# A change to a kernel

A Trainium2 kernel in raw Bass. Each change is traced through the code before it is run; then its result is given, and at the end why.

## The inputs

From the reference program:

~~~python
kernel_name = 'mk_seq_postln_d1_jaxref_r8_7f67aa'
~~~

The reference program's inputs, by name, type and shape:

~~~text
L0_attn_X: float32 [1, 1024, 256]
L0_attn_W_in: float32 [768, 256]
L0_attn_b_in: float32 [768]
L0_attn_W_out: float32 [256, 256]
L0_attn_b_out: float32 [256]
L0_ffn_gate_w: float32 [256, 8]
L0_ffn_fc1_w: float32 [8, 256, 256]
L0_ffn_fc1_b: float32 [8, 256]
L0_ffn_fc2_w: float32 [8, 256, 256]
L0_ffn_fc2_b: float32 [8, 256]
L0_ffn_alpha: float32 [8]
~~~

## The kernel

This version passes the check below.

~~~python
from contextlib import ExitStack
import numpy as np
import concourse.bass as bass
from concourse import mybir
ALU = mybir.AluOpType
ACT = mybir.ActivationFunctionType
AX_X = mybir.AxisListType.X
F32 = mybir.dt.float32
F32R = mybir.dt.float32r
P = 128
ROPE_THETA = 10000.0
LN_EPS = 1e-5
NORM_FLOOR = 1e-12
BIAS_LOW = 32
MASKED = -3.0e38
WARM_LOADS = 16
WARM_NORM = 5
def layer_kernel(nc, x_tok, x_t, w_kv_t, w_q_t, w_out_t, b_rows, rope_tok, rope_t,
                 columns, expert_w, fc2_b, out):
    _, T, D = x_tok.shape
    S = T * P
    KD = D // P
    E = expert_w.shape[0]
    ROT = 2 * rope_tok.shape[-1]
    HALF = rope_tok.shape[-1]
    NH = S // 512
    TPH = T // NH
    BIAS_ROWS = BIAS_LOW + 2 * E
    assert (D, KD, NH, E, T) == (256, 2, 2, 8, 8)
    with ExitStack() as ctx:
        def sb(name, shape, dt=F32):
            return ctx.enter_context(nc.sbuf_tensor(name, shape, dt))
        def sem(name):
            return ctx.enter_context(nc.semaphore(name))
        ps = ctx.enter_context(nc.psum_tensor("ps", [P, 8, 512], F32))
        xT = sb("xT", [P, KD, S])
        wkv = sb("wkv", [P, KD, 2 * D])
        wq = sb("wq", [P, KD, D + ROT])
        wout = sb("wout", [P, KD, D])
        brow = sb("brow", [P, 3 * D])
        bkv, bout = brow[:, 0:2 * D], brow[:, 2 * D:3 * D]
        rtok = sb("rtok", [P, 2, T, HALF])
        rT = sb("rT", [P, 2, S])
        wraw = sb("wraw", [P, 2, 4 * D])
        cols = sb("cols", [P, columns.shape[1]])
        bq = cols[:, 0:3]
        gw = cols[:, 3:3 + KD * E].rearrange("p (k e) -> p k e", k=KD)
        b1 = cols[:, 3 + KD * E:3 + 2 * KD * E].rearrange("p (e k) -> p e k", k=KD)
        alp = cols[:, 3 + 2 * KD * E:3 + 2 * KD * E + E]
        order = cols[:, 3 + 2 * KD * E + E:3 + 2 * KD * E + 2 * E]
        b1_now = sb("b1_now", [P, 2, KD])
        b2 = sb("b2", [BIAS_ROWS, D])
        fT_hi = sb("fT_hi", [P, KD, S], F32R)
        fT_lo = sb("fT_lo", [P, KD, S], F32R)
        wkv_hi = sb("wkv_hi", [P, KD, 2 * D], F32R)
        wkv_lo = sb("wkv_lo", [P, KD, 2 * D], F32R)
        wq_hi = sb("wq_hi", [P, KD, D + ROT], F32R)
        wq_lo = sb("wq_lo", [P, KD, D + ROT], F32R)
        kv = sb("kv", [P, T, 2 * D])
        ksq = sb("ksq", [P, T])
        knorm = sb("knorm", [P, T])
        kfloor = sb("kfloor", [P, T])
        krec = sb("krec", [P, T])
        acol = sb("acol", [P, KD])
        wo_hi = sb("wo_hi", [P, KD, D], F32R)
        wo_lo = sb("wo_lo", [P, KD, D], F32R)
        qa = sb("qa", [P, NH, 512])
        qb = sb("qb", [P, NH, 512])
        qT = sb("qT", [P, KD, S])
        gT_hi = sb("gT_hi", [P, KD, S], F32R)
        gT_lo = sb("gT_lo", [P, KD, S], F32R)
        z = sb("z", [P, T, D])
        acc = sb("acc", [P, T, D])
        x1 = sb("x1", [P, T, D])
        rot_a, rot_b = (x1[:, i * T // 2:(i + 1) * T // 2, :].rearrange("p t (u r) -> p (t u) r", r=ROT)
                        for i in range(2))
        stats = sb("stats", [P, T, 6])
        mv = sb("mv", [P, T, 2])
        sd = sb("sd", [P, T])
        sd_unused = sb("sd_unused", [P, 1])
        rstd = sb("rstd", [P, T])
        shift = sb("shift", [P, T])
        ident = sb("ident", [P, P])
        eps = sb("eps", [P, 1])
        zero = sb("zero", [P, 1])
        gpad = sb("gpad", [P, KD, P], F32R)
        lgT = sb("lgT", [2 * E, S])
        lgp = sb("lgp", [P, T, 2 * E])
        lg = sb("lg", [P, T, E])
        lg2 = sb("lg2", [P, T, E])
        hit = sb("hit", [P, T, E])
        sel = sb("sel", [P, 2, T, E])
        top = sb("top", [P, 2, T])
        which = sb("which", [P, 2, T])
        gap = sb("gap", [P, T])
        th = sb("th", [P, T])
        wt = sb("wt", [P, 2, T])
        comb = sb("comb", [P, T, E])
        comb_p = sb("comb_p", [P, T, 2 * BIAS_LOW])
        combT = sb("combT", [BIAS_ROWS, S], F32R)
        b2_parts = sb("b2_parts", [BIAS_ROWS, D], F32R)
        w_hi = sb("w_hi", [P, 2, 4 * D], F32R)
        w_lo = sb("w_lo", [P, 2, 4 * D], F32R)
        h = kv[:, 0:2 * NH, :]
        gE_hi, gE_lo = wkv_hi, wkv_lo
        scaled = x1[:, T - 2:T, :]
        l_wq, l_wout, l_brow, l_rtok, l_rT, l_cols, l_b2, l_x = (
            sem(f"l_{n}") for n in "wq wout brow rtok rT cols b2 x".split())
        l_wkv = [sem(f"l_wkv{k}") for k in range(KD)]
        l_xT = [sem(f"l_xT{c}") for c in range(4)]
        l_exp = [sem(f"l_exp{slot}") for slot in range(2)]
        stored = sem("stored")
        wkv_hi_ok, wkv_lo_ok, xT_hi_ok, xT_lo_ok, wq_hi_ok, wq_lo_ok = (
            sem(n) for n in "wkv_hi_ok wkv_lo_ok xT_hi_ok xT_lo_ok wq_hi_ok wq_lo_ok".split())
        kv_mm, kv_ok, rot_parts, rot_ok, vrot_parts, vrot_ok, kv_prod, ksq_ok, knorm_ok, kfloor_ok, krec_ok = (
            sem(n) for n in "kv_mm kv_ok rot_parts rot_ok vrot_parts vrot_ok kv_prod ksq_ok knorm_ok kfloor_ok krec_ok".split())
        q_mm, qab_ok, q_rot_ok, q_pass_ok, q_hi_ok, q_rot_lo_ok, q_pass_lo_ok = (
            sem(n) for n in "q_mm qab_ok q_rot_ok q_pass_ok q_hi_ok q_rot_lo_ok q_pass_lo_ok".split())
        a_mm, acol_ok, wo_hi_ok, wo_lo_ok = (sem(n) for n in "a_mm acol_ok wo_hi_ok wo_lo_ok".split())
        o_mm, res_dbl, res_ok, z_ok, stats_ok, mv_ok, sd_ok, rstd_ok, shift_ok, x1_ok, x1T_mm, x1_hi_ok, x1_lo_ok = (
            sem(n) for n in "o_mm res_dbl res_ok z_ok stats_ok mv_ok sd_ok rstd_ok shift_ok x1_ok x1T_mm x1_hi_ok x1_lo_ok".split())
        ident0, ident_ok, gpad0, comb_p0, gate_hi_ok, gate_ok, b2_hi_ok, b2_ok = (
            sem(n) for n in "ident0 ident_ok gpad0 comb_p0 gate_hi_ok gate_ok b2_hi_ok b2_ok".split())
        lg_mm, lgT_ok, lgp_mm, lgp_ok, route, gap_ok, th_ok, comb_p_ok, combT_mm, combT_ok, bias_mm, bias_ok = (
            sem(n) for n in "lg_mm lgT_ok lgp_mm lgp_ok route gap_ok th_ok comb_p_ok combT_mm combT_ok bias_mm bias_ok".split())
        const_ok, b1_ok, w_part, w1_ok, w2_ok, h_ok, g_hi_ok, g_lo_ok, y_mm, y_ok = (
            sem(n) for n in "const_ok b1_ok w_part w1_ok w2_ok h_ok g_hi_ok g_lo_ok y_mm y_ok".split())
        fc1_mm = [sem(f"fc1_mm{n}") for n in range(NH)]
        stats2_ok, mv2_ok, sd2_ok, rstd2_ok, shift2_ok, out_ok, out_dve_ok, y_scaled, last_sum = (
            sem(n) for n in "stats2_ok mv2_ok sd2_ok rstd2_ok shift2_ok out_ok out_dve_ok y_scaled last_sum".split())
        def raw(part):
            return part.bitcast(F32)
        def half(n):
            return slice(n * 512, (n + 1) * 512)
        def tile(t):
            return slice(t * P, (t + 1) * P)
        POOL_ROTATES = ((0, 2), (2, 3), (4, 6), (6, 7))
        DVE_ROTATES = (3, 7)
        def pairs(ap):
            return ap.rearrange("p t (i c) -> p t i c", c=2)
        def rotary_product(t0, t1, part, c):
            tiles = slice(t0, t1)
            return (pairs((rot_a, rot_b)[part][:, tiles, :])[:, :, :, c],
                    pairs(kv[:, tiles, 0:ROT])[:, :, :, c if part == 0 else 1 - c], rtok[:, part, tiles, :])
        def rotary_sum(t0, t1, c):
            tiles = slice(t0, t1)
            return (pairs(kv[:, tiles, 0:ROT])[:, :, :, c], pairs(rot_a[:, tiles, :])[:, :, :, c],
                    pairs(rot_b[:, tiles, :])[:, :, :, c])
        X1T_BANK = (2, 3, 0, 2, 4, 5, 6, 7)
        BIAS_BANK = (0, 1, 6, 7)
        def g_parts(e, n, m):
            if e is LAST and n == 1:
                return gE_hi[:, m, :], gE_lo[:, m, :]
            return gT_hi[:, m, half(n)], gT_lo[:, m, half(n)]
        LAST = E - 1
        MADE = ((LAST - 1, 0), (LAST - 1, 1), (LAST - 1, 2), (LAST, 0), (LAST, 1), (LAST - 1, 3), (LAST, 2), (LAST, 3))
        TAKEN = tuple(p for p in MADE if p != (LAST - 1, 3))
        def made(e, j):
            return 4 * (E - 2) + MADE.index((e, j)) + 1 if isinstance(e, int) and e >= LAST - 1 else e * 4 + (j + 1)
        def taken(e, j):
            return 4 * (E - 2) + TAKEN.index((e, j)) + 1 if isinstance(e, int) and e >= LAST - 1 else e * 4 + (j + 1)
        block = ctx.enter_context(nc.Block())
        @block.sync
        def _(sp):
            def load_x_t(c):
                part = slice(c * 256, (c + 1) * 256)
                sp.dma_start(xT[:, :, part], x_t[:, :, part]).then_inc(l_xT[c], 16)
            sp.dma_start(wkv[:, 0, :], w_kv_t[:, 0, :]).then_inc(l_wkv[0], 16)
            load_x_t(0)
            sp.dma_start(wkv[:, 1, :], w_kv_t[:, 1, :]).then_inc(l_wkv[1], 16)
            load_x_t(1)
            sp.dma_start(brow[:], b_rows.partition_broadcast(P)).then_inc(l_brow, 16)
            load_x_t(2)
            load_x_t(3)
            sp.dma_start(rtok[:], rope_tok).then_inc(l_rtok, 16)
            sp.dma_start(wq[:], w_q_t).then_inc(l_wq, 16)
            sp.dma_start(acc[:], x_tok).then_inc(l_x, 16)
            sp.dma_start(cols[:], columns).then_inc(l_cols, 16)
            sp.dma_start(rT[:], rope_t).then_inc(l_rT, 16)
            sp.dma_start(wout[:], w_out_t).then_inc(l_wout, 16)
            sp.dma_start(b2[:], fc2_b).then_inc(l_b2, 16)
            for e in range(2):
                sp.dma_start(wraw[:, e, :], expert_w[e]).then_inc(l_exp[e], 16)
            with sp.Fori(1, E // 2) as pair:
                for slot in range(2):
                    sp.wait_ge(w2_ok, pair * 2 + (slot - 1))
                    sp.dma_start(wraw[:, slot, :], expert_w[bass.ds(pair * 2 + slot, 1)].squeeze(0))\
                      .then_inc(l_exp[slot], 16)
            for j in range(T // 2):
                if j < T // 2 - 1:
                    sp.wait_ge(out_ok, 2 * j + 2)
                else:
                    sp.wait_ge(out_dve_ok, 2)
                sp.dma_start(out[2 * j * P:(2 * j + 2) * P, :].rearrange("(t p) d -> p t d", p=P),
                             z[:, 2 * j:2 * j + 2, :]).then_inc(stored, 16)
            sp.wait_ge(stored, 16 * (T // 2))
        @block.gpsimd
        def _(pool):
            g = nc.gpsimd
            g.memset(ident[:], 0.0).then_inc(ident0, 1)
            g.memset(zero[:], 0.0).then_inc(const_ok, 1)
            g.memset(eps[:], LN_EPS).then_inc(const_ok, 1)
            g.memset(raw(gpad[:]), 0.0).then_inc(gpad0, 1)
            g.memset(comb_p[:], 0.0).then_inc(comb_p0, 1)
            pool.wait_ge(ident0, 1)
            g.affine_select(out=ident[:], in_=ident[:], compare_op=ALU.not_equal, fill=1.0, base=0,
                            pattern=[[-1, P]], channel_multiplier=1).then_inc(ident_ok, 1)
            pool.wait_ge(l_rtok, 16)
            for i, (t0, t1) in enumerate(POOL_ROTATES):
                pool.wait_ge(kv_ok, t1)
                for c in range(2):
                    g.tensor_tensor(*rotary_product(t0, t1, 0, c), ALU.mult)
                    g.tensor_tensor(*rotary_product(t0, t1, 1, c), ALU.mult).then_inc(rot_parts, 1)
                pool.wait_ge(rot_parts, 2 * i + 2)
                pool.wait_ge(ksq_ok, t1)
                g.tensor_tensor(*rotary_sum(t0, t1, 0), ALU.subtract)
                g.tensor_tensor(*rotary_sum(t0, t1, 1), ALU.add).then_inc(rot_ok, 1)
            pool.wait_ge(l_brow, 16)
            for n in range(NH):
                pool.wait_ge(res_dbl, n + 1)
                four = slice(n * TPH, (n + 1) * TPH)
                g.tensor_tensor(acc[:, four, :], acc[:, four, :], bout.unsqueeze(1).to_broadcast([P, TPH, D]),
                                ALU.add).then_inc(res_ok, 1)
            for n in range(NH):
                pool.wait_ge(q_hi_ok, 2 * n + 1)
                g.tensor_tensor(gT_lo[:, 1, half(n)], qT[:, 1, half(n)], raw(gT_hi[:, 1, half(n)]),
                                ALU.subtract).then_inc(q_pass_lo_ok, 1)
            pool.wait_ge(l_cols, 16)
            pool.wait_ge(gpad0, 1)
            g.tensor_copy(gpad[:, :, 0:E], gw).then_inc(gate_hi_ok, 1)
            pool.wait_ge(l_b2, 16)
            g.tensor_copy(b2_parts[:], b2[:]).then_inc(b2_hi_ok, 1)
            pool.wait_ge(gate_hi_ok, 1)
            g.tensor_tensor(gpad[:, :, E:2 * E], gw, raw(gpad[:, :, 0:E]), ALU.subtract).then_inc(gate_ok, 1)
            pool.wait_ge(b2_hi_ok, 1)
            pool.wait_ge(gate_ok, 1)
            low_rows = slice(BIAS_LOW, BIAS_ROWS)
            g.tensor_tensor(b2_parts[low_rows, :], b2[low_rows, :], raw(b2_parts[low_rows, :]),
                            ALU.subtract).then_inc(b2_ok, 1)
            def split(slot, part, n_parts, ok):
                cols = slice(part * 2 * D, (part + 1) * 2 * D)
                src = wraw[:, slot, cols]
                g.tensor_tensor(w_hi[:, slot, cols], src, zero[:].to_broadcast([P, 2 * D]),
                                ALU.add).then_inc(w_part, 1)
                pool.wait_ge(w_part, n_parts)
                g.tensor_tensor(w_lo[:, slot, cols], src, raw(w_hi[:, slot, cols]), ALU.subtract).then_inc(ok, 1)
            pool.wait_ge(b2_ok, 1)
            pool.wait_ge(const_ok, 1)
            for e in range(2):
                pool.wait_ge(l_exp[e], 16)
                split(e, 0, 2 * e + 1, w1_ok)
                split(e, 1, 2 * e + 2, w2_ok)
            with pool.Fori(1, E // 2) as pair:
                e0 = pair * 2
                for slot in range(2):
                    pool.wait_ge(l_exp[slot], pair * 16 + 16)
                    pool.wait_ge(fc1_mm[1], e0 * 2 + (2 * slot - 2))
                    split(slot, 0, e0 * 2 + (2 * slot + 1), w1_ok)
                    pool.wait_ge(y_mm, e0 * 4 + (4 * slot - 4))
                    split(slot, 1, e0 * 2 + (2 * slot + 2), w2_ok)
            pool.wait_ge(y_ok, taken(LAST - 2, 3))
            for i in range(2):
                pool.wait_ge(y_scaled, i + 1)
                g.tensor_tensor(acc[:, T - 2 + i, :], acc[:, T - 2 + i, :], scaled[:, i, :],
                                ALU.add).then_inc(last_sum, 1)
        @block.scalar
        def _(act):
            a = nc.scalar
            def x_high(c):
                part = slice(c * 256, (c + 1) * 256)
                act.wait_ge(l_xT[c], 16)
                a.copy(fT_hi[:, :, part], xT[:, :, part]).then_inc(xT_hi_ok, 1)
            for k in range(KD):
                act.wait_ge(l_wkv[k], 16)
                a.copy(wkv_hi[:, k, :], wkv[:, k, :]).then_inc(wkv_hi_ok, 1)
                x_high(k)
            x_high(2)
            x_high(3)
            act.wait_ge(l_wq, 16)
            a.copy(wq_hi[:], wq[:]).then_inc(wq_hi_ok, 1)
            for t in range(T):
                act.wait_ge(kv_ok, t + 1)
                a.activation(gT_lo[:, t // TPH, (t % TPH) * D:(t % TPH + 1) * D], kv[:, t, 0:D], ACT.Square,
                             accum_out=ksq[:, t:t + 1]).then_inc(ksq_ok, 1)
                if t % TPH == TPH - 1:
                    act.wait_ge(ksq_ok, t + 1)
                    q4 = slice(t - TPH + 1, t + 1)
                    a.activation(knorm[:, q4], ksq[:, q4], ACT.Sqrt).then_inc(knorm_ok, 1)
                if t in (3, 5):
                    if t == 3:
                        act.wait_ge(l_x, 16)
                    four = slice((t - 3) // 2 * TPH, ((t - 3) // 2 + 1) * TPH)
                    a.mul(acc[:, four, :], acc[:, four, :], 2.0).then_inc(res_dbl, 1)
            act.wait_ge(l_cols, 16)
            for n in range(NH):
                act.wait_ge(q_mm, 3 * n + 3)
                a.activation(qT[:, 1, half(n)], ps[:, (6, 1)[n], :], ACT.Identity,
                             bias=bq[:, 1:2]).then_inc(q_pass_ok, 1)
                act.wait_ge(q_pass_ok, n + 1)
                a.copy(gT_hi[:, 1, half(n)], qT[:, 1, half(n)]).then_inc(q_hi_ok, 1)
                act.wait_ge(q_rot_ok, n + 1)
                a.copy(gT_hi[:, 0, half(n)], qT[:, 0, half(n)]).then_inc(q_hi_ok, 1)
            def root(j):
                act.wait_ge(mv_ok, 2 * j + 2)
                a.activation(sd[:, 2 * j:2 * j + 2], mv[:, 2 * j:2 * j + 2, 1], ACT.Sqrt,
                             bias=eps[:]).then_inc(sd_ok, 1)
            def x1_high(t):
                act.wait_ge(x1T_mm, t + 1)
                a.copy(fT_hi[:, :, tile(t)], ps[:, X1T_BANK[t], 0:D].rearrange("p (k c) -> p k c", k=KD))\
                 .then_inc(x1_hi_ok, 1)
            act.wait_ge(const_ok, 2)
            def normalise(j, src, dst, shifts, done):
                act.wait_ge(shifts, j + 1)
                for t in (2 * j, 2 * j + 1):
                    a.activation(dst[:, t, :], src[:, t, :], ACT.Identity, scale=rstd[:, t:t + 1],
                                 bias=shift[:, t:t + 1]).then_inc(done, 1)
            root(0)
            normalise(0, z, x1, shift_ok, x1_ok)
            for j in range(1, T // 2):
                root(j)
                if j < T // 2 - 1:
                    x1_high(2 * j - 2)
                    x1_high(2 * j - 1)
                normalise(j, z, x1, shift_ok, x1_ok)
            def gelu(e, n, m, bias):
                i = 2 * n + m
                act.wait_ge(fc1_mm[n], e * 2 + (m + 1))
                if not isinstance(e, int) or e > 0:
                    act.wait_ge(g_lo_ok, e * 4 + (i - 3))
                a.activation(h[:, i, :], ps[:, i, :], ACT.Gelu, bias=bias[:, m:m + 1]).then_inc(h_ok, 1)
                act.wait_ge(h_ok, e * 4 + (i + 1))
                a.copy(g_parts(e, n, m)[0], h[:, i, :]).then_inc(g_hi_ok, 1)
            for t in range(4, T):
                x1_high(t)
            gelu(0, 0, 0, b1[:, 0, :])
            gelu(0, 0, 1, b1[:, 0, :])
            for n in range(NH):
                act.wait_ge(lg_mm, n + 1)
                a.copy(lgT[:, half(n)], ps[0:2 * E, 4 + n, :]).then_inc(lgT_ok, 1)
            gelu(0, 1, 0, b1[:, 0, :])
            act.wait_ge(lgp_mm, 1)
            a.copy(lgp[:], ps[:, 6, 0:T * 2 * E].rearrange("p (t c) -> p t c", t=T)).then_inc(lgp_ok, 1)
            gelu(0, 1, 1, b1[:, 0, :])
            act.wait_ge(gap_ok, 1)
            a.activation(th[:], gap[:], ACT.Tanh, scale=0.5).then_inc(th_ok, 1)
            for n in range(NH):
                for m in range(KD):
                    gelu(1, n, m, b1[:, 1, :])
            for c in range(2):
                act.wait_ge(combT_mm, c + 1)
                a.copy(combT[:, half(c)], ps[0:BIAS_ROWS, 6 + c, :]).then_inc(combT_ok, 1)
            with act.Fori(1, E // 2 - 1) as pair:
                e0 = pair * 2
                a.copy(b1_now[:], b1[:, bass.ds(e0, 2), :]).then_inc(b1_ok, 1)
                act.wait_ge(b1_ok, pair)
                for slot in range(2):
                    for n in range(NH):
                        for m in range(KD):
                            gelu(e0 + slot, n, m, b1_now[:, slot, :])
            for e in (LAST - 1, LAST):
                for n in range(NH):
                    for m in range(KD):
                        gelu(e, n, m, b1[:, e, :])
            a.activation(sd_unused[:], eps[:], ACT.Sqrt)
            act.wait_ge(y_mm, made(LAST - 1, 3))
            for i in range(2):
                a.activation(scaled[:, i, :], ps[:, 7, i * D:(i + 1) * D], ACT.Copy,
                             scale=comb[:, T - 2 + i, LAST - 1:LAST]).then_inc(y_scaled, 1)
            def root2(j):
                act.wait_ge(mv2_ok, 2 * j + 2)
                a.activation(sd[:, 2 * j:2 * j + 2], mv[:, 2 * j:2 * j + 2, 1], ACT.Sqrt,
                             bias=eps[:]).then_inc(sd2_ok, 1)
            root2(0)
            normalise(0, acc, z, shift2_ok, out_ok)
            root2(1)
            root2(2)
            normalise(1, acc, z, shift2_ok, out_ok)
            root2(3)
            normalise(2, acc, z, shift2_ok, out_ok)
        @block.vector
        def _(dve):
            v = nc.vector
            def kv_low(k):
                dve.wait_ge(wkv_hi_ok, k + 1)
                v.tensor_tensor(wkv_lo[:, k, :], wkv[:, k, :], raw(wkv_hi[:, k, :]),
                                ALU.subtract).then_inc(wkv_lo_ok, 1)
            def x_low(c):
                part = slice(c * 256, (c + 1) * 256)
                dve.wait_ge(xT_hi_ok, c + 1)
                v.tensor_tensor(fT_lo[:, :, part], xT[:, :, part], raw(fT_hi[:, :, part]),
                                ALU.subtract).then_inc(xT_lo_ok, 1)
            def kv_out(t):
                dve.wait_ge(kv_mm, t + 1)
                v.tensor_tensor(kv[:, t, :], ps[:, t % 4, :], bkv, ALU.add).then_inc(kv_ok, 1)
            def rotate(t):
                i = DVE_ROTATES.index(t)
                dve.wait_ge(kv_ok, t + 1)
                for c in range(2):
                    v.tensor_tensor(*rotary_product(t, t + 1, 0, c), ALU.mult)
                    v.tensor_tensor(*rotary_product(t, t + 1, 1, c), ALU.mult).then_inc(vrot_parts, 1)
                dve.wait_ge(vrot_parts, 2 * i + 2)
                dve.wait_ge(ksq_ok, t + 1)
                v.tensor_tensor(*rotary_sum(t, t + 1, 0), ALU.subtract)
                v.tensor_tensor(*rotary_sum(t, t + 1, 1), ALU.add).then_inc(vrot_ok, 1)
            def kv_product(t):
                if t in DVE_ROTATES:
                    dve.wait_ge(vrot_ok, DVE_ROTATES.index(t) + 1)
                else:
                    dve.wait_ge(rot_ok, [t < t1 for _, t1 in POOL_ROTATES].index(True) + 1)
                v.tensor_tensor(z[:, t, :], kv[:, t, 0:D], kv[:, t, D:2 * D], ALU.mult).then_inc(kv_prod, 1)
            def k_reciprocal(n):
                q4 = slice(n * TPH, (n + 1) * TPH)
                dve.wait_ge(knorm_ok, n + 1)
                v.tensor_scalar(kfloor[:, q4], knorm[:, q4], NORM_FLOOR, None, ALU.max).then_inc(kfloor_ok, 1)
                dve.wait_ge(kfloor_ok, n + 1)
                v.reciprocal(krec[:, q4], kfloor[:, q4]).then_inc(krec_ok, 1)
            kv_low(0)
            x_low(0)
            kv_low(1)
            x_low(1)
            dve.wait_ge(l_brow, 16)
            kv_out(0)
            x_low(2)
            kv_out(1)
            x_low(3)
            kv_out(2)
            kv_out(3)
            dve.wait_ge(l_rtok, 16)
            rotate(3)
            kv_out(4)
            dve.wait_ge(wq_hi_ok, 1)
            v.tensor_tensor(wq_lo[:], wq[:], raw(wq_hi[:]), ALU.subtract).then_inc(wq_lo_ok, 1)
            kv_product(0)
            kv_out(5)
            kv_product(1)
            kv_product(2)
            kv_out(6)
            kv_product(3)
            k_reciprocal(0)
            kv_out(7)
            rotate(7)
            k_reciprocal(1)
            for t in range(4, T):
                kv_product(t)
            def q_rotate(n):
                dve.wait_ge(q_mm, 3 * n + 1)
                v.scalar_tensor_tensor(out=qa[:, n, :], in0=ps[:, (4, 7)[n], :], scalar=bq[:, 0:1],
                                       in1=rT[:, 0, half(n)], op0=ALU.add, op1=ALU.mult).then_inc(qab_ok, 1)
                dve.wait_ge(q_mm, 3 * n + 2)
                v.scalar_tensor_tensor(out=qb[:, n, :], in0=ps[:, (5, 0)[n], :], scalar=bq[:, 2:3],
                                       in1=rT[:, 1, half(n)], op0=ALU.add, op1=ALU.mult).then_inc(qab_ok, 1)
                dve.wait_ge(qab_ok, 2 * n + 2)
                v.tensor_tensor(qT[:, 0, half(n)], qa[:, n, :], qb[:, n, :], ALU.add).then_inc(q_rot_ok, 1)
            def q_low(n):
                dve.wait_ge(q_hi_ok, 2 * n + 2)
                v.tensor_tensor(gT_lo[:, 0, half(n)], qT[:, 0, half(n)], raw(gT_hi[:, 0, half(n)]),
                                ALU.subtract).then_inc(q_rot_lo_ok, 1)
            dve.wait_ge(l_cols, 16)
            dve.wait_ge(l_rT, 16)
            q_rotate(0)
            q_low(0)
            dve.wait_ge(a_mm, 1)
            v.tensor_copy(acol[:], ps[:, 2:4, 0]).then_inc(acol_ok, 1)
            dve.wait_ge(l_wout, 16)
            dve.wait_ge(acol_ok, 1)
            for k in range(KD):
                v.tensor_scalar(wo_hi[:, k, :], wout[:, k, :], acol[:, k:k + 1], None,
                                ALU.mult).then_inc(wo_hi_ok, 1)
            for k in range(KD):
                dve.wait_ge(wo_hi_ok, k + 1)
                v.scalar_tensor_tensor(out=wo_lo[:, k, :], in0=wout[:, k, :], scalar=acol[:, k:k + 1],
                                       in1=raw(wo_hi[:, k, :]), op0=ALU.mult,
                                       op1=ALU.subtract).then_inc(wo_lo_ok, 1)
            q_rotate(1)
            def first_sum(j):
                for t in (2 * j, 2 * j + 1):
                    dve.wait_ge(o_mm, t + 1)
                    v.tensor_tensor(z[:, t, :], ps[:, 4 + t % 4, 0:D], acc[:, t, :], ALU.add).then_inc(z_ok, 1)
            def first_stats(j):
                for t in (2 * j, 2 * j + 1):
                    dve.wait_ge(z_ok, t + 1)
                    v.bn_stats(stats[:, t, :], z[:, t, :]).then_inc(stats_ok, 1)
                for t in (2 * j, 2 * j + 1):
                    dve.wait_ge(stats_ok, t + 1)
                    v.bn_aggr(mv[:, t, :], stats[:, t, :]).then_inc(mv_ok, 1)
            def norm_scales(j, roots, recs, done):
                two = slice(2 * j, 2 * j + 2)
                dve.wait_ge(roots, j + 1)
                v.reciprocal(rstd[:, two], sd[:, two]).then_inc(recs, 1)
                dve.wait_ge(recs, j + 1)
                v.scalar_tensor_tensor(out=shift[:, two], in0=mv[:, two, 0], scalar=-1.0, in1=rstd[:, two],
                                       op0=ALU.mult, op1=ALU.mult).then_inc(done, 1)
            def x1_low(t):
                dve.wait_ge(x1_hi_ok, t + 1)
                v.tensor_tensor(fT_lo[:, :, tile(t)], ps[:, X1T_BANK[t], 0:D].rearrange("p (k c) -> p k c", k=KD),
                                raw(fT_hi[:, :, tile(t)]), ALU.subtract).then_inc(x1_lo_ok, 1)
            dve.wait_ge(res_ok, 1)
            first_sum(0)
            q_low(1)
            first_stats(0)
            first_sum(1)
            first_stats(1)
            norm_scales(0, sd_ok, rstd_ok, shift_ok)
            dve.wait_ge(res_ok, 2)
            for j in range(2, T // 2):
                first_sum(j)
                first_stats(j)
                norm_scales(j - 1, sd_ok, rstd_ok, shift_ok)
                x1_low(2 * j - 4)
                x1_low(2 * j - 3)
            norm_scales(T // 2 - 1, sd_ok, rstd_ok, shift_ok)
            for t in range(4, T):
                x1_low(t)
            def g_low(e, n, m):
                i = 2 * n + m
                dve.wait_ge(g_hi_ok, e * 4 + (i + 1))
                high, low = g_parts(e, n, m)
                v.tensor_tensor(low, h[:, i, :], raw(high), ALU.subtract).then_inc(g_lo_ok, 1)
            def combine_pair(e, j, first=False):
                dve.wait_ge(y_mm, made(e, j))
                if e is LAST and j == 3:
                    dve.wait_ge(last_sum, 2)
                elif not first:
                    dve.wait_ge(y_ok, taken(e - 1, j))
                for t in (2 * j, 2 * j + 1):
                    w = comb[:, t, e:e + 1] if isinstance(e, int) else comb[:, t, bass.ds(e, 1)]
                    last = v.scalar_tensor_tensor(
                        out=acc[:, t, :], in0=ps[:, 4 + j, (t % 2) * D:(t % 2 + 1) * D], scalar=w,
                        in1=(x1 if first else acc)[:, t, :], op0=ALU.mult, op1=ALU.add)
                last.then_inc(y_ok, 1)
            def combine(e, n, first=False):
                combine_pair(e, 2 * n, first)
                combine_pair(e, 2 * n + 1, first)
            g_low(0, 0, 0)
            g_low(0, 0, 1)
            g_low(0, 1, 0)
            steps = [0]
            def step(ins):
                steps[0] += 1
                ins.then_inc(route, 1)
                dve.wait_ge(route, steps[0])
            def per_tile(ap):
                return ap.unsqueeze(2).to_broadcast([P, T, E])
            order_b = order.unsqueeze(1).to_broadcast([P, T, E])
            dve.wait_ge(lgp_ok, 1)
            step(v.tensor_tensor(lg[:], lgp[:, :, 0:E], lgp[:, :, E:2 * E], ALU.add))
            def largest(k, src):
                step(v.reduce_max(top[:, k, :], src[:], axis=AX_X))
                step(v.tensor_tensor(hit[:], src[:], per_tile(top[:, k, :]), ALU.is_equal))
                step(v.tensor_tensor(hit[:], hit[:], order_b, ALU.mult))
                step(v.reduce_max(which[:, k, :], hit[:], axis=AX_X))
                step(v.tensor_tensor(sel[:, k, :, :], order_b, per_tile(which[:, k, :]), ALU.is_equal))
            largest(0, lg)
            g_low(0, 1, 1)
            step(v.scalar_tensor_tensor(out=lg2[:], in0=sel[:, 0, :, :], scalar=MASKED, in1=lg[:],
                                        op0=ALU.mult, op1=ALU.add))
            largest(1, lg2)
            v.tensor_tensor(gap[:], top[:, 0, :], top[:, 1, :], ALU.subtract).then_inc(gap_ok, 1)
            dve.wait_ge(th_ok, 1)
            v.tensor_scalar(wt[:, 0, :], th[:], 0.5, 0.5, ALU.mult, ALU.add)
            step(v.tensor_scalar(wt[:, 1, :], th[:], -0.5, 0.5, ALU.mult, ALU.add))
            v.tensor_tensor(hit[:], sel[:, 0, :, :], per_tile(wt[:, 0, :]), ALU.mult)
            step(v.tensor_tensor(lg2[:], sel[:, 1, :, :], per_tile(wt[:, 1, :]), ALU.mult))
            step(v.tensor_tensor(lg[:], hit[:], lg2[:], ALU.add))
            step(v.tensor_tensor(comb[:], lg[:], alp.unsqueeze(1).to_broadcast([P, T, E]), ALU.mult))
            dve.wait_ge(comb_p0, 1)
            copies = comb_p[:].rearrange("p t (i c) -> p t i c", i=2)
            comb_b = comb[:].unsqueeze(2).to_broadcast([P, T, 2, E])
            step(v.tensor_copy(copies[:, :, :, 0:E].bitcast(F32R), comb_b))
            v.tensor_tensor(copies[:, :, :, E:2 * E], comb_b, copies[:, :, :, 0:E], ALU.subtract)\
             .then_inc(comb_p_ok, 1)
            combine(0, 0, first=True)
            combine(0, 1, first=True)
            for m in range(KD):
                g_low(1, 0, m)
            for m in range(KD):
                g_low(1, 1, m)
            for j in range(T // 2):
                dve.wait_ge(bias_mm, j + 1)
                dve.wait_ge(y_ok, j + 1)
                v.tensor_tensor(acc[:, 2 * j:2 * j + 2, :],
                                ps[:, BIAS_BANK[j], :].rearrange("p (t d) -> p t d", t=2),
                                acc[:, 2 * j:2 * j + 2, :], ALU.add).then_inc(bias_ok, 1)
            dve.wait_ge(bias_ok, 4)
            combine(1, 0)
            def expert(e, before):
                for m in range(KD):
                    g_low(e, 0, m)
                combine(before, 1)
                for m in range(KD):
                    g_low(e, 1, m)
            with dve.Fori(1, E // 2 - 1) as pair:
                for slot in range(2):
                    expert(pair * 2 + slot, pair * 2 + (slot - 1))
                    combine(pair * 2 + slot, 0)
            expert(LAST - 1, LAST - 2)
            combine(LAST - 1, 0)
            def last_stats(j):
                dve.wait_ge(y_ok, taken(LAST, j))
                for t in (2 * j, 2 * j + 1):
                    v.bn_stats(stats[:, t, :], acc[:, t, :]).then_inc(stats2_ok, 1)
                for t in (2 * j, 2 * j + 1):
                    dve.wait_ge(stats2_ok, t + 1)
                    v.bn_aggr(mv[:, t, :], stats[:, t, :]).then_inc(mv2_ok, 1)
            g_low(LAST, 0, 0)
            g_low(LAST, 0, 1)
            g_low(LAST, 1, 0)
            combine_pair(LAST - 1, 2)
            g_low(LAST, 1, 1)
            combine_pair(LAST, 0)
            last_stats(0)
            combine_pair(LAST, 1)
            last_stats(1)
            norm_scales(0, sd2_ok, rstd2_ok, shift2_ok)
            combine_pair(LAST, 2)
            last_stats(2)
            norm_scales(1, sd2_ok, rstd2_ok, shift2_ok)
            combine_pair(LAST, 3)
            last_stats(3)
            norm_scales(2, sd2_ok, rstd2_ok, shift2_ok)
            dve.wait_ge(sd2_ok, 4)
            v.reciprocal(rstd[:, 6:8], sd[:, 6:8]).then_inc(rstd2_ok, 1)
            dve.wait_ge(rstd2_ok, 4)
            for t in (6, 7):
                v.tensor_scalar(z[:, t, :], acc[:, t, :], mv[:, t, 0:1], rstd[:, t:t + 1],
                                ALU.subtract, ALU.mult).then_inc(out_dve_ok, 1)
        @block.tensor
        def _(pe):
            def product(dst, terms):
                for k, (lh, ll, rh, rl) in enumerate(terms):
                    nc.tensor.matmul(dst, lh, rh, start=k == 0, stop=False)
                    nc.tensor.matmul(dst, lh, rl, start=False, stop=False)
                    last = nc.tensor.matmul(dst, ll, rh, start=False, stop=k == len(terms) - 1)
                return last
            def stay_warm(n):
                for _ in range(n):
                    nc.tensor.matmul(ps[:, 1, 0:P], ident[:], ident[:], start=True, stop=True)
            pe.wait_ge(ident_ok, 1)
            stay_warm(WARM_LOADS)
            for t in range(T):
                pe.wait_ge(xT_lo_ok, t // 2 + 1)
                if t >= 4:
                    pe.wait_ge(kv_ok, t - 3)
                for k in range(KD):
                    if t == 0:
                        pe.wait_ge(wkv_lo_ok, k + 1)
                    f_hi, f_lo = fT_hi[:, k, tile(t)], fT_lo[:, k, tile(t)]
                    nc.tensor.matmul(ps[:, t % 4, :], f_hi, wkv_hi[:, k, :], start=k == 0, stop=False)
                    nc.tensor.matmul(ps[:, t % 4, :], f_hi, wkv_lo[:, k, :], start=False, stop=False)
                    last = nc.tensor.matmul(ps[:, t % 4, :], f_lo, wkv_hi[:, k, :], start=False, stop=k == KD - 1)
                last.then_inc(kv_mm, 1)
            def q_half(n):
                for m, bank in zip((0, 2, 1), ((4, 5, 6), (7, 0, 1))[n]):
                    if bank < 4:
                        pe.wait_ge(kv_ok, 4 + bank + 1)
                    product(ps[:, bank, :], [(wq_hi[:, k, tile(m)], wq_lo[:, k, tile(m)],
                                              fT_hi[:, k, half(n)], fT_lo[:, k, half(n)]) for k in range(KD)])\
                        .then_inc(q_mm, 1)
            pe.wait_ge(wq_lo_ok, 1)
            q_half(0)
            pe.wait_ge(kv_ok, T)
            for t in range(T):
                pe.wait_ge(kv_prod, t + 1)
                pe.wait_ge(krec_ok, t // TPH + 1)
                for k in range(KD):
                    last = nc.tensor.matmul(ps[:, 2 + k, 0:1], z[:, t, tile(k)], krec[:, t:t + 1],
                                            start=t == 0, stop=t == T - 1)
            last.then_inc(a_mm, 1)
            q_half(1)
            pe.wait_ge(wo_lo_ok, KD)
            for t in range(T):
                pe.wait_ge(q_rot_lo_ok, t // TPH + 1)
                pe.wait_ge(q_pass_lo_ok, t // TPH + 1)
                if t == 3:
                    pe.wait_ge(qab_ok, 3)
                if t >= 4:
                    pe.wait_ge(z_ok, t - 3)
                product(ps[:, 4 + t % 4, 0:D], [(gT_hi[:, k, tile(t)], gT_lo[:, k, tile(t)],
                                                 wo_hi[:, k, :], wo_lo[:, k, :]) for k in range(KD)])\
                    .then_inc(o_mm, 1)
            def x1_transpose(t):
                pe.wait_ge(x1_ok, t + 1)
                if t == 3:
                    pe.wait_ge(x1_lo_ok, 1)
                if t >= 4:
                    pe.wait_ge(z_ok, t + 1)
                for k in range(KD):
                    last = nc.tensor.transpose(ps[:, X1T_BANK[t], tile(k)], x1[:, t, tile(k)], ident[:])
                last.then_inc(x1T_mm, 1)
            def fc1(e, slot, n):
                for m in range(KD):
                    if not isinstance(e, int) or e > 0:
                        pe.wait_ge(h_ok, e * 4 + (2 * n + m - 3))
                    product(ps[:, 2 * n + m, :],
                            [(w_hi[:, slot, k * D + m * P:k * D + (m + 1) * P],
                              w_lo[:, slot, k * D + m * P:k * D + (m + 1) * P],
                              fT_hi[:, k, half(n)], fT_lo[:, k, half(n)]) for k in range(KD)])\
                        .then_inc(fc1_mm[n], 1)
            def fc2_pair(e, slot, j):
                if e is LAST and j == 3:
                    pe.wait_ge(y_scaled, 2)
                elif not isinstance(e, int) or e > 0:
                    pe.wait_ge(y_ok, taken(e - 1, j))
                g = [g_parts(e, j // 2, k) for k in range(KD)]
                for t in (2 * j, 2 * j + 1):
                    last = product(ps[:, 4 + j, (t % 2) * D:(t % 2 + 1) * D],
                                   [(g[k][0][:, tile(t % TPH)], g[k][1][:, tile(t % TPH)],
                                     w_hi[:, slot, (2 + k) * D:(3 + k) * D],
                                     w_lo[:, slot, (2 + k) * D:(3 + k) * D]) for k in range(KD)])
                last.then_inc(y_mm, 1)
            def fc2(e, slot, n):
                pe.wait_ge(g_lo_ok, e * 4 + (2 * n + 2))
                fc2_pair(e, slot, 2 * n)
                fc2_pair(e, slot, 2 * n + 1)
            for j in range(2):
                x1_transpose(2 * j)
                x1_transpose(2 * j + 1)
                stay_warm(WARM_NORM)
            pe.wait_ge(w1_ok, 1)
            pe.wait_ge(x1_lo_ok, 4)
            fc1(0, 0, 0)
            for t in range(4, T):
                x1_transpose(t)
            pe.wait_ge(gate_ok, 1)
            pe.wait_ge(x1_lo_ok, T)
            for n in range(NH):
                for k in range(KD):
                    nc.tensor.matmul(ps[:, 4 + n, :], gpad[:, k, :], fT_hi[:, k, half(n)], start=k == 0, stop=False)
                    last = nc.tensor.matmul(ps[:, 4 + n, :], gpad[:, k, :], fT_lo[:, k, half(n)],
                                            start=False, stop=k == KD - 1)
                last.then_inc(lg_mm, 1)
            fc1(0, 0, 1)
            pe.wait_ge(lgT_ok, 2)
            for t in range(T):
                last = nc.tensor.transpose(ps[:, 6, t * 2 * E:(t + 1) * 2 * E], lgT[:, tile(t)],
                                           ident[0:2 * E, 0:2 * E])
            last.then_inc(lgp_mm, 1)
            pe.wait_ge(w2_ok, 1)
            fc2(0, 0, 0)
            pe.wait_ge(w1_ok, 2)
            fc1(1, 1, 0)
            pe.wait_ge(lgp_ok, 1)
            fc2(0, 0, 1)
            fc1(1, 1, 1)
            pe.wait_ge(comb_p_ok, 1)
            pe.wait_ge(y_ok, 4)
            for t in range(T):
                last = nc.tensor.transpose(ps[0:BIAS_ROWS, 6 + t // 4, tile(t % 4)], comb_p[:, t, 0:BIAS_ROWS],
                                           ident[:])
                if t % 4 == 3:
                    last.then_inc(combT_mm, 1)
            pe.wait_ge(w2_ok, 2)
            pe.wait_ge(g_lo_ok, 6)
            fc2_pair(1, 1, 0)
            pe.wait_ge(b2_ok, 1)
            for j in range(T // 2):
                pe.wait_ge(combT_ok, j // 2 + 1)
                for t in (2 * j, 2 * j + 1):
                    last = nc.tensor.matmul(ps[:, BIAS_BANK[j], (t % 2) * D:(t % 2 + 1) * D], combT[:, tile(t)],
                                            b2_parts[:], start=True, stop=True)
                last.then_inc(bias_mm, 1)
            fc2_pair(1, 1, 1)
            def expert(e, before, slot):
                pe.wait_ge(w1_ok, e + 1)
                pe.wait_ge(bias_ok, 2)
                fc1(e, slot, 0)
                pe.wait_ge(bias_ok, T // 2)
                fc2(before, 1 - slot, 1)
                fc1(e, slot, 1)
                pe.wait_ge(w2_ok, e + 1)
                fc2(e, slot, 0)
            with pe.Fori(1, E // 2 - 1) as pair:
                for slot in range(2):
                    expert(pair * 2 + slot, pair * 2 + (slot - 1), slot)
            expert(LAST - 1, LAST - 2, 0)
            pe.wait_ge(w1_ok, E)
            fc1(LAST, 1, 0)
            fc1(LAST, 1, 1)
            pe.wait_ge(g_lo_ok, 4 * (E - 1))
            fc2_pair(LAST - 1, 0, 2)
            pe.wait_ge(w2_ok, E)
            fc2(LAST, 1, 0)
            fc2_pair(LAST - 1, 0, 3)
            fc2(LAST, 1, 1)
def kernel(**inputs):
    import concourse.bacc as bacc
    from concourse.bass_utils import run_bass_kernel_spmd
    a = {k.replace("L0_", ""): np.asarray(v) for k, v in inputs.items()}
    x = a["attn_X"][0]
    S, D = x.shape
    T, KD, ROT = S // P, D // P, D // 2
    def blocks(m):
        return m.reshape(-1, P, m.shape[-1]).transpose(1, 0, 2)
    w_in, b_in = a["attn_W_in"], a["attn_b_in"]
    swap = np.arange(ROT) ^ 1
    w_q = np.concatenate([w_in[:D], w_in[:ROT][swap]])
    b_q = np.concatenate([b_in[:D], b_in[:ROT][swap]]).reshape(-1, P).T
    inv_freq = (np.float32(1.0) / np.float32(ROPE_THETA) ** (np.arange(0, ROT, 2, dtype=np.float32)
                                                             / np.float32(ROT))).astype(np.float32)
    angle = np.arange(S, dtype=np.float32)[:, None] * inv_freq[None, :]
    cos, sin = np.cos(angle), np.sin(angle)
    rope_tok = np.stack([t.reshape(T, P, ROT // 2).transpose(1, 0, 2) for t in (cos, sin)], axis=1)
    sign = np.where(np.arange(ROT) % 2 == 0, -1.0, 1.0).astype(np.float32)
    rope_t = np.stack([np.repeat(cos, 2, axis=1).T, np.repeat(sin, 2, axis=1).T * sign[:, None]], axis=1)
    E = a["ffn_gate_w"].shape[1]
    experts = np.concatenate([a["ffn_fc1_w"].reshape(E, KD, P, D), a["ffn_fc2_w"].reshape(E, KD, P, D)],
                             axis=1).transpose(0, 2, 1, 3).reshape(E, P, 4 * D)
    columns = np.concatenate([
        b_q,
        blocks(a["ffn_gate_w"]).reshape(P, -1),
        a["ffn_fc1_b"].reshape(E, KD, P).transpose(2, 0, 1).reshape(P, -1),
        np.broadcast_to(a["ffn_alpha"], (P, E)),
        np.broadcast_to(np.arange(E, 0, -1, dtype=np.float32), (P, E)),
    ], axis=1)
    arrays = {
        "x_tok": x.reshape(T, P, D).transpose(1, 0, 2),
        "x_t": blocks(x.T),
        "w_kv_t": blocks(w_in[D:].T),
        "w_q_t": blocks(w_q.T),
        "w_out_t": blocks(a["attn_W_out"].T),
        "b_rows": np.concatenate([b_in[D:], a["attn_b_out"]]),
        "rope_tok": rope_tok,
        "rope_t": rope_t,
        "columns": columns,
        "expert_w": experts,
        "fc2_b": np.concatenate([a["ffn_fc2_b"]] * ((BIAS_LOW + 2 * E) // E)),
    }
    nc = bacc.Bacc("TRN2", target_bir_lowering=False, num_devices=1)
    send, args = {}, []
    for name, value in arrays.items():
        value = np.ascontiguousarray(value)
        send[f"in_{name}"] = value
        args.append(nc.dram_tensor(f"in_{name}", value.shape, F32, kind="ExternalInput").ap())
    out = nc.dram_tensor("out", (S, D), F32, kind="ExternalOutput")
    layer_kernel(nc, *args, out.ap())
    result = run_bass_kernel_spmd(nc, [send], core_ids=[0])
    return result.results[0]["out"].reshape(1, S, D)
~~~

## The check

Each version is built for the chip and then run in the instruction-level simulator with its race detector on. The run must end, and the outputs must be finite and agree with the reference within bounds. A version can fail by a data race, a semaphore race, a deadlock, NaN or inf, wrong values, a read of memory that it has not written, or a refusal by the build. The simulator fills memory that was never written with NaN and refuses most reads of bytes that still belong to an earlier tile. The race detector takes semaphore waits and drains, with what follows from them, as order. Queue order serves between TensorE's matmuls and transposes, except in the row-tile case below; on another engine it does not order a compute instruction's write after an earlier compute instruction's read, whatever the distance. It also counts as data races, when nothing orders them, two engines on one PSUM bank and 32-partition quadrant, reads included; two matmuls from different row tiles of one tiling mode into one bank and quadrant; and two Pool instructions in which different Q7 cores both read or both write the same 16 partitions, the cores being counted from each operand's start partition. A wait on an engine's compute instruction covers its earlier compute instructions. Most reads of SBUF or PSUM bytes last written under another tensor's name are refused, padding included.

## Change 1, to the kernel above

~~~diff
--- before.py
+++ after.py
@@ -263,6 +263,9 @@
                 pool.wait_ge(y_scaled, i + 1)
                 g.tensor_tensor(acc[:, T - 2 + i, :], acc[:, T - 2 + i, :], scaled[:, i, :],
                                 ALU.add).then_inc(last_sum, 1)
+            pool.wait_ge(y_scaled, 3)
+            pool.wait_ge(last_sum, 2)
+            g.tensor_tensor(acc[:, T - 1, :], acc[:, T - 1, :], scaled[:, 1, :], ALU.add).then_inc(last_sum, 1)
         @block.scalar
         def _(act):
             a = nc.scalar
@@ -371,12 +374,16 @@
                 a.activation(sd[:, 2 * j:2 * j + 2], mv[:, 2 * j:2 * j + 2, 1], ACT.Sqrt,
                              bias=eps[:]).then_inc(sd2_ok, 1)
             root2(0)
+            root2(1)
             normalise(0, acc, z, shift2_ok, out_ok)
-            root2(1)
+            act.wait_ge(y_mm, made(LAST, 3))
+            act.wait_ge(last_sum, 2)
+            a.activation(scaled[:, 1, :], ps[:, 7, D:2 * D], ACT.Copy,
+                         scale=comb[:, T - 1, LAST:E]).then_inc(y_scaled, 1)
+            normalise(1, acc, z, shift2_ok, out_ok)
             root2(2)
-            normalise(1, acc, z, shift2_ok, out_ok)
+            normalise(2, acc, z, shift2_ok, out_ok)
             root2(3)
-            normalise(2, acc, z, shift2_ok, out_ok)
         @block.vector
         def _(dve):
             v = nc.vector
@@ -522,7 +529,7 @@
                     dve.wait_ge(last_sum, 2)
                 elif not first:
                     dve.wait_ge(y_ok, taken(e - 1, j))
-                for t in (2 * j, 2 * j + 1):
+                for t in (2 * j,) if e is LAST and j == 3 else (2 * j, 2 * j + 1):
                     w = comb[:, t, e:e + 1] if isinstance(e, int) else comb[:, t, bass.ds(e, 1)]
                     last = v.scalar_tensor_tensor(
                         out=acc[:, t, :], in0=ps[:, 4 + j, (t % 2) * D:(t % 2 + 1) * D], scalar=w,
@@ -598,6 +605,8 @@
             def last_stats(j):
                 dve.wait_ge(y_ok, taken(LAST, j))
                 for t in (2 * j, 2 * j + 1):
+                    if t == T - 1:
+                        dve.wait_ge(last_sum, 3)
                     v.bn_stats(stats[:, t, :], acc[:, t, :]).then_inc(stats2_ok, 1)
                 for t in (2 * j, 2 * j + 1):
                     dve.wait_ge(stats2_ok, t + 1)
@@ -613,11 +622,11 @@
             last_stats(1)
             norm_scales(0, sd2_ok, rstd2_ok, shift2_ok)
             combine_pair(LAST, 2)
+            norm_scales(1, sd2_ok, rstd2_ok, shift2_ok)
             last_stats(2)
-            norm_scales(1, sd2_ok, rstd2_ok, shift2_ok)
             combine_pair(LAST, 3)
+            norm_scales(2, sd2_ok, rstd2_ok, shift2_ok)
             last_stats(3)
-            norm_scales(2, sd2_ok, rstd2_ok, shift2_ok)
             dve.wait_ge(sd2_ok, 4)
             v.reciprocal(rstd[:, 6:8], sd[:, 6:8]).then_inc(rstd2_ok, 1)
             dve.wait_ge(rstd2_ok, 4)
~~~

### Trace

1. Hunks in order.
- Pool tail: adds waits `y_scaled` 3 and `last_sum` 2, then `acc[:, 7] += scaled[:, 1]`, raising `last_sum` to 3.
- ScalarE tail: order becomes root2(0), root2(1), normalise(0), a new Copy from `ps[:, 7, D:2 * D]` into `scaled[:, 1, :]` (waits `y_mm` made(7,3), `last_sum` 2; raises `y_scaled` to 3), normalise(1), root2(2), normalise(2), root2(3).
- `combine_pair`: for e=7, j=3 only tile t=6 is handled, reading `ps[:, 7, 0:D]`.
- `last_stats`: waits `last_sum` 3 before `bn_stats` of tile 7.
- VectorE tail: `norm_scales(1)` moves before `last_stats(2)`, `norm_scales(2)` before `last_stats(3)`.

2. Counts. E=8, LAST=7, base 4*(E-2)=24. MADE has 8 entries and (7,3) is last, so made(7,3)=32; made(6,3)=30. TAKEN has 7 entries: taken(7,0)=28, (7,1)=29, (7,2)=30, (7,3)=31. `y_mm` reaches 32 at `fc2_pair(7,1,3)`, which first waits `pe.wait_ge(y_scaled, 2)`. That pair writes bank 4+3=7: tile 6 to columns 0:256, tile 7 to columns 256:512.

3. New queue orders after the change.
ScalarE: two scaled copies (y_scaled 1, 2), root2(0) [mv2_ok 2], root2(1) [mv2_ok 4], normalise(0) [shift2_ok 1], new Copy [y_mm 32, last_sum 2], normalise(1) [shift2_ok 2], root2(2) [mv2_ok 6], normalise(2) [shift2_ok 3], root2(3) [mv2_ok 8].
VectorE: combine(7,0), last_stats(0), combine(7,1), last_stats(1), norm_scales(0) [sd2_ok 1], combine(7,2), norm_scales(1) [sd2_ok 2], last_stats(2), combine(7,3) [y_mm 32, last_sum 2], norm_scales(2) [sd2_ok 3], last_stats(3) [y_ok 31, last_sum 3], final [sd2_ok 4].

4. Is there a wait cycle? mv2_ok 2 and 4 come from last_stats(0), (1), which need nothing from the ScalarE tail. shift2_ok 1 follows sd2_ok 1. The new Copy needs y_mm 32: PE needs y_ok taken(6,2)=27 and y_scaled 2, both earlier; `last_sum` 2 comes from Pool after y_scaled 2. shift2_ok 2 needs sd2_ok 2, given by root2(1) ahead of the Copy. mv2_ok 6 comes from last_stats(2). sd2_ok 3 from root2(2) releases norm_scales(2), then normalise(2). last_sum 3 needs y_scaled 3, already issued. mv2_ok 8 releases root2(3). Every wait is met; no deadlock.

5. Are the new operands legal? The Copy has the same form as `a.activation(scaled[:, i, :], ps[:, 7, i * D:(i + 1) * D], ACT.Copy, ...)`: fp32 PSUM input, SBUF output; `comb[:, 7, 7:8]` is a [128,1] pointer. Pool touches only SBUF, all operands from partition 0. `comb` was written long before: ScalarE waited `combT_mm`, which follows `comb_p_ok`, which follows the `comb` step.

6. `scaled[:, 1, :]` (= `x1[:, 7, :]`): the new write follows Pool's second add, its last reader, through `act.wait_ge(last_sum, 2)`. Pool's new read follows `pool.wait_ge(y_scaled, 3)`. Pool's rewrite of `acc[:, 7]` follows its own earlier add through `pool.wait_ge(last_sum, 2)`. `bn_stats` of tile 7 follows `last_sum` 3. These SBUF accesses are ordered, and each semaphore keeps one incrementing engine. The sum for tile 7 still gains comb[7,7] times expert 7's output once.

7. PSUM bank 7: two readers now. ScalarE reads `ps[:, 7, D:2 * D]` on all 128 partitions; VectorE in combine_pair(7,3) reads `ps[:, 4 + j, 0:D]` = `ps[:, 7, 0:256]` on all 128 partitions. The Trainium skill, page "PSUM — Partial Sum Buffer", states that a ScalarE read and a VectorE read on one bank and quadrant collide, even on disjoint columns; the check counts this as a data race.

8. Does the ScalarE read come after the VectorE read? Its waits are y_mm 32, last_sum 2 and, earlier, shift2_ok 1 and mv2_ok 4. These cover VectorE only up to norm_scales(0), before combine(7,3). `y_mm` 32 covers PE's waits of y_ok up to 27; Pool's last_sum 2 covers y_ok taken(5,3)=24. No order this way.

9. Does the VectorE read come after the ScalarE read? Before combine(7,3) VectorE has waited sd2_ok 2 (root2(1), issued before the Copy), y_mm 32 (y_scaled 2) and last_sum 2 (y_scaled 2). The first VectorE wait that covers the Copy is sd2_ok 3 in norm_scales(2), placed after combine(7,3). Both reads are released by the same `y_mm` value 32, unordered on bank 7.

10. Remaining moves. `sd` and `rstd`/`shift` slices for j=0..3 are disjoint pairs; norm_scales(j) reads `mv` pair j after sd2_ok j+1, which follows mv2_ok. normalise(2) reads `acc[:, 4:6]` after shift2_ok 3. `out_ok` counts 2, 4, 6 are unchanged for the stores.

11. Weighing. The build should accept the kernel, no wait cycle exists and the values add up. The one fault is structural and holds on every schedule: the ScalarE Copy from bank 7 columns 256:512 and the VectorE read of bank 7 columns 0:256 have no order either way. The forecast is a data race reported as a PSUM bank conflict.

Verdict before the run: it fails with a data race (chance of passing: 4 in 100).

### Result

The version failed with a data race.

~~~text
PsumBankConflict: PSUM bank conflict (core 0): DVE READ(ps) and the earlier Activation READ(ps) both use PSUM bank 7, partitions 0-31, and nothing orders them: the earlier instruction is Activation instruction #125 and engine DVE is only synchronized with Activation instructions through #122.
Prior Instruction I-533 : ACT Activation wait:S[last_sum]>=2 out=[dt.float32@x1_set+1792:[[2048, 128], [1, 256]]] in=[dt.float32@ps_set+3840:[[4096, 128], [1, 256]], 0, dt.float32@comb_set+63:[[64, 128], [1, 1]], 0] func=ActivationFunctionType.Copy  update:S[y_scaled]++1
Current Instruction I-1086 : DVE TensorScalarPtr wait:S[last_sum]>=2 out=[dt.float32@acc_set+1536:[[2048, 128], [1, 256]]] in=[dt.float32@ps_set+3584:[[4096, 128], [1, 256]], dt.float32@comb_set+55:[[64, 128], [1, 1]], dt.float32@acc_set+1536:[[2048, 128], [1, 256]]] op0=AluOpType.mult reverse0=False op1=AluOpType.add reverse1=False apply_transpose=False is_tensor_scalar_addr=False is_scalar_tensor_tensor=True is_tensor_tensor_scan=False negate_second_output=False  update:S[y_ok]++1
~~~

## Trying a fix

Steps 7 to 9 found this fault. Activation I-533 is the new Copy reading `ps` at 3840; DVE I-1086 is `combine_pair(LAST, 3)` reading at 3584, both in bank 7. VectorE must wait for `y_scaled` 3; that keeps the Copy from waiting on VectorE's combine.

~~~diff
--- before.py
+++ after.py
@@ -528,4 +528,5 @@
                 if e is LAST and j == 3:
                     dve.wait_ge(last_sum, 2)
+                    dve.wait_ge(y_scaled, 3)
                 elif not first:
                     dve.wait_ge(y_ok, taken(e - 1, j))
~~~

The third `y_scaled` increment completes the Copy, so VectorE's read of bank 7 now follows it. The new risk is a cycle, but the Copy needs only `mv2_ok` 4, `shift2_ok` 1, `y_mm` 32 and `last_sum` 2, all supplied without `combine_pair(LAST, 3)`. Only ScalarE raises `y_scaled`, so the count is unambiguous. The arithmetic is unchanged, and a hidden second fault in the reordered tail looks unlikely. Chance of passing: 94 in 100.

The patched version passed the check.

The run confirms that waiting for `y_scaled` 3 orders the two reads and that no second fault shows; the patched version was not run on a chip. The patch cures the fault. VectorE's tile-6 combine can then overlap neither the Copy nor `normalise(0)`, which stands before the Copy in ScalarE's queue. "VectorE must wait for `y_scaled` 3" is too strong: a ScalarE wait for `y_ok` 31 before the Copy would order them too, without a cycle.

## Why change 1 failed

The rule comes from the check, and the Trainium skill, page "PSUM — Partial Sum Buffer", agrees: two engines on one bank and quadrant collide, disjoint columns included. Before the change, ScalarE's reads of bank 7 came before `y_scaled` 2, which `fc2_pair` and `last_sum` 2 carried forward to VectorE. A chip could go wrong too: per that page, overlapping reads raise `PSUM_COLLISION` and mostly return wrong data (not run).

The trace in hindsight. The forecast was right. Steps 7 to 9 decided it: they named the two readers of bank 7 and tested the order both ways. The patched version, which differs by one wait, agrees with steps 4 to 6 and 10: the simulator found no second fault.

To carry over. When a change lets two engines access one PSUM bank and quadrant, reads and disjoint columns included, check that waits, direct or through other engines, put one access after the other has completed; a wait for the same matmul on both engines does not order their reads against each other.
